# A change to a kernel

A Trainium2 kernel in Tile. Each change is traced through the code before it is run; then its result is given, and at the end why.

## The inputs

From the reference program:

~~~python
kernel_name = 'mk_seq_postln_d2_jaxref_r8_9fad40'
~~~

The reference program's inputs, by name, type and shape:

~~~text
L0_attn_x: float32 [32, 256, 128]
L0_attn_Wq: float32 [128, 128]
L0_attn_Wk: float32 [128, 128]
L0_attn_Wv: float32 [128, 128]
L0_attn_Wp: float32 [128, 128]
L0_attn_bp: float32 [128]
L0_attn_rel_embed: float32 [256, 128]
L0_ffn_router_w: float32 [128, 14]
L0_ffn_rms_w: float32 [14, 128]
L0_ffn_w1: float32 [14, 128, 256]
L0_ffn_w2: float32 [14, 256, 128]
L0_ffn_rms_w_s: float32 [2, 128]
L0_ffn_w1_s: float32 [2, 128, 256]
L0_ffn_w2_s: float32 [2, 256, 128]
L1_attn_ln1_g: float32 [128]
L1_attn_ln1_b: float32 [128]
L1_attn_Wk: float32 [128, 128]
L1_attn_Wv: float32 [128, 128]
L1_attn_Wr: float32 [128, 128]
L1_attn_Wo: float32 [128, 128]
L1_attn_time_decay: float32 [128]
L1_attn_time_first: float32 [128]
L1_attn_mix_k: float32 [128]
L1_attn_mix_v: float32 [128]
L1_attn_mix_r: float32 [128]
L1_attn_ln2_g: float32 [128]
L1_attn_ln2_b: float32 [128]
L1_attn_Wfk: float32 [128, 512]
L1_attn_Wfv: float32 [512, 128]
L1_attn_Wfr: float32 [128, 128]
L1_ffn_ln1_w: float32 [128]
L1_ffn_ln1_b: float32 [128]
L1_ffn_in_proj_w: float32 [384, 128]
L1_ffn_in_proj_b: float32 [384]
L1_ffn_out_proj_w: float32 [128, 128]
L1_ffn_out_proj_b: float32 [128]
L1_ffn_ln2_w: float32 [128]
L1_ffn_ln2_b: float32 [128]
L1_ffn_router_w: float32 [8, 128]
L1_ffn_w1: float32 [8, 128, 256]
L1_ffn_w2: float32 [8, 256, 128]
~~~

## The kernel

This version passes the check below. Parts that the changes do not touch are left out, as marked.

~~~python
import math
from contextlib import ExitStack
import concourse.bass as bass
import concourse.tile as tile
from concourse import mybir
from concourse.masks import make_identity
F32 = mybir.dt.float32
AF = mybir.ActivationFunctionType
ALU = mybir.AluOpType
AX = mybir.AxisListType
PSUM = bass.MemoryType.PSUM
P = 128
# ... lines 13 to 23 left out
class Kernel:
# ... lines 25 to 244 left out
    def rel_attention(self):
        nc, tc = self.nc, self.tc
        U = OCT * NH
        with ExitStack() as ctx:
# ... lines 249 to 502 left out
            def finish(o):
# ... lines 504 to 508 left out
                if o == 1:
                    while OCT - 1 not in prepared:
# ... lines 511 to 535 left out
            def background(n):
                while n > 0 and work:
                    steps = work.pop(0)
                    try:
                        next(steps)
# ... lines 541 to 546 left out
            with tc.manual_schedule(engines={mybir.EngineType.PE}):
                weighed = None
                for u in range(U + 2):
# ... lines 550 to 569 left out
                    if s is not None:
# ... lines 571 to 573 left out
                        for steps in sends * 2:
                            next(steps, None)
# ... lines 576 to 718 left out
        before = ps_pool.tile([P, T, e], F32, tag=tag, name="ps_before")
        nc.tensor.matmul(before, tri, both, start=True, stop=True)
# ... lines 721 to 777 left out
    ):
# ... lines 779 to 784 left out
        def load():
            g = next(numbers, None)
# ... lines 787 to 851 left out
        def run(ahead=None):
            while len(loaded) < 3:
# ... lines 854 to 940 left out
    def moe0(self):
# ... lines 942 to 949 left out
        def collect(i):
            o, n = i // 2, NT // 2
            first = n * (i % 2)
            x, t0 = self.X[o], NT * (o % 2)
            def add(k, t, y):
                nc.vector.scalar_tensor_tensor(
                    x[:, t, :], y, gate[k][:, NT * o + t : NT * o + t + 1],
                    x[:, t, :], ALU.mult, ALU.add,
                )
            waiting = []
            y = big("y")
            for u in range(n):
                t = first + u
                here = []
                for k in range(2):
                    self.gather(
                        y[:, 2 * u + k], self.slots0[o // 2][1],
                        wheres[o // 2][:, k, t0 + t : t0 + t + 1], o < 2,
                    )
                    here.append((k, t, y[:, 2 * u + k]))
                for w in waiting:
                    add(*w)
                waiting = here
                yield
            for w in waiting:
                add(*w)
            xs, ts = x[:, first : first + n], slice(n * i, n * (i + 1))
            self.again(self.scale1[:, ts], *self.norm_tiles(xs, xs, n, o < 2), n)
            yield
        with ExitStack() as ctx:
            wp = ctx.enter_context(tc.tile_pool(name="m_w", bufs=1))
            work = ctx.enter_context(tc.tile_pool(name="m_2", bufs=2))
            ps_t = ctx.enter_context(tc.tile_pool(name="m_t", bufs=3, space=PSUM))
            ps_h = ctx.enter_context(tc.tile_pool(name="m_h", bufs=3, space=PSUM))
            ps_y = ctx.enter_context(tc.tile_pool(name="m_y", bufs=2, space=PSUM))
            w = wp.tile([P, E, 512], F32, tag="w", name="w")
            w1 = wp.tile([P, 2, 256], F32, tag="w1", name="w1")
            w2 = wp.tile([P, 2, 2, D], F32, tag="w2", name="w2")
            for e in range(2):
                nc.sync.dma_start(out=w1[:, e, :], in_=ins["L0_ffn_w1_s"][e])
                nc.sync.dma_start(
                    out=w2[:, e], in_=ins["L0_ffn_w2_s"][e].rearrange("(k p) d -> p k d", p=P)
                )
                nc.gpsimd.tensor_scalar(
                    w1[:, e, :], w1[:, e, :], self.rms[:, 14 + e : 15 + e], None, ALU.mult
                )
            def load_routed():
                for e in range(E):
                    nc.sync.dma_start(out=w[:, e, 0:256], in_=ins["L0_ffn_w1"][e])
                    nc.sync.dma_start(
                        out=w[:, e, 256:512].rearrange("p (k d) -> p k d", d=D),
                        in_=ins["L0_ffn_w2"][e].rearrange("(k p) d -> p k d", p=P),
                    )
                    nc.gpsimd.tensor_scalar(
                        w[:, e, 0:256], w[:, e, 0:256], self.rms[:, e : e + 1], None, ALU.mult
                    )
            xhts = {}
            def turn(o):
                xh = big(f"xh{o}")
                r = self.rms0[:, NT * o : NT * (o + 1)]
                nc.gpsimd.tensor_mul(xh, self.X[o], bc(r.unsqueeze(2), [P, NT, D]))
                xht = xhts[o] = work.tile([P, NT, P], F32, tag="xht", name="xht")
                self.transposes(ps_t, "t", xh, lambda t0, ps: self.copy(xht[:, t0 : t0 + 4], ps))
            def shared(o, tiles=range(0, NT, 4)):
                for t0 in tiles:
                    for _ in self.experts(
                        (ps_h, ps_y, work),
                        xhts[o][:, t0 : t0 + 4].rearrange("p t n -> p (t n)"),
                        self.X[o][:, t0 : t0 + 4], None, w1, w2, 0, 2, AF.Silu,
                    ):
                        pass
            def routed(a):
                put, copy = ((nc.vector.tensor_copy, self.copy), (nc.scalar.copy, nc.scalar.copy))[a]
                with tc.manual_schedule(engines={mybir.EngineType.PE}):
                    self.sorted_experts(
                        (ps_t, ps_h, ps_y, work), *self.slots0[a], self.expert0[a], w, E,
                        AF.Silu, put, copy, (nc.vector, nc.scalar)[a], sent=self.sent0[a],
                    )[1]()
            turn(0)
            shared(0, (0, 4))
            for _ in self.route0(
                3, work, lambda: work.tile([P, 4, P], F32, tag="sxt", name="rxt"), ps_t, "t"
            ):
                pass
            consts = self.slot_constants(self.tiles(wp), E)
            for _ in self.slots0_of(1, consts, self.tiles(wp), ps_t, "t"):
                pass
            turn(1)
            for _ in self.send0(1, work):
                pass
            shared(0, (8, 12))
            load_routed()
            turn(2)
            shared(1)
            turn(3)
# ... lines 1045 to 1055 stand in the diff
        with ExitStack() as ctx:
            wp = ctx.enter_context(tc.tile_pool(name="r_w", bufs=1))
            two = ctx.enter_context(tc.tile_pool(name="r_2", bufs=2))
            ps_t = ctx.enter_context(tc.tile_pool(name="r_t", bufs=2, space=PSUM))
            ps_m = ctx.enter_context(tc.tile_pool(name="r_m", bufs=4, space=PSUM))
            ps_o = ctx.enter_context(tc.tile_pool(name="r_o", bufs=2, space=PSUM))
            c, m = self.r_cols, self.r_mats
            wfk, wo, wfv = m["Wfk"], m["Wo"], self.wfv
            ew = wp.tile([P, UB, N], F32, tag="ew", name="ew")
            nc.vector.tensor_copy(ew, bc(c["time_decay"].unsqueeze(2), [P, UB, N]))
            nc.vector.memset(ew[:, :, 0:1], 0.0)
            nt = {}
            for n in ("xn", "yn"):
# ... lines 1069 to 1075 stand in the diff
                def put(t0, ps):
                    u = t0 // 2
                    nc.scalar.activation(
                        out[:, u : u + 2, 1:],
                        ps.rearrange("p (b f) t -> p b (f t)", f=2), AF.Identity,
                        bias=b, scale=g,
                    )
                self.transposes(ps_t, "t", h, put)
                return out
            def tokens(i):
                u0 = UT * (i % 2)
                return self.X[i // 2][:, u0 : u0 + UT]
            flat = lambda t: t.rearrange("p b n -> p (b n)")
            class Unit:
                pass
            units = []
            for i in range(B // UB):
                q = Unit()
                q.i, q.x = i, tokens(i)
                units.append(q)
            def scaled(q):
                q.h = two.tile([P, UT, D], F32, tag="ln1", name="ln_h1", bufs=1)
                for t in range(UT):
                    s0 = UT * q.i + t
                    nc.scalar.mul(q.h[:, t, :], q.x[:, t, :], self.scale1[:, s0 : s0 + 1])
            def enter(q):
                q.xn = turned(q.i, "xn", q.h, c["ln1_g"], c["ln1_b"])
            def mixdot(q, n, u):
                ps = ps_m.tile([P, 2, N], F32, tag="m", name="ps_m")
                now, before = self.mixed[n]
                nc.tensor.matmul(ps, now, q.xn[:, u : u + 2, 1:], start=True, stop=False)
                nc.tensor.matmul(ps, before, q.xn[:, u : u + 2, 0:N], start=False, stop=True)
                return ps
            def time_mix(q):
                ek = two.tile([P, UB, N], F32, tag="ek", name="ek")
                ekv = two.tile([P, UB, N], F32, tag="ekv", name="ekv")
                rr = two.tile([P, UB, N], F32, tag="rr", name="rr")
                for u in range(0, UB, 2):
                    ps = mixdot(q, "k", u)
                    nc.scalar.activation(ek[:, u : u + 2, 1:], ps[:, :, 1:], AF.Exp)
                    nc.scalar.activation(
                        ek[:, u : u + 2, 0:1], ps[:, :, 0:1], AF.Exp, bias=c["time_first"]
                    )
                sb = two.tile([P, UB, N], F32, tag="sb", name="sb")
                nc.vector.tensor_tensor_scan(flat(sb), flat(ew), flat(ek), 0.0, ALU.mult, ALU.add)
                nc.vector.tensor_scalar(sb, sb, 1e-8, None, ALU.add)
                nc.vector.reciprocal(sb, sb)
                for u in range(0, UB, 2):
                    ps = mixdot(q, "v", u)
                    nc.vector.tensor_tensor(
                        ekv[:, u : u + 2, :], ek[:, u : u + 2, :], ps, ALU.mult
                    )
                for u in range(0, UB, 2):
                    ps = mixdot(q, "r", u)
                    nc.scalar.activation(rr[:, u : u + 2, :], ps, AF.Tanh, scale=0.5)
                sa = q.sa = two.tile([P, UB, N], F32, tag="sa", name="sa")
                nc.vector.tensor_tensor_scan(
                    flat(sa), flat(ew), flat(ekv), 0.0, ALU.mult, ALU.add
                )
                nc.vector.scalar_tensor_tensor(sa, rr, 1.0, sa, ALU.add, ALU.mult)
                nc.vector.tensor_tensor(sa, sa, sb, ALU.mult)
            def leave(q):
                y = q.y = two.tile([P, UT, D], F32, tag="y", name="y")
                for t0 in range(0, UT, 4):
                    ps = ps_o.tile([P, 4, D], F32, tag="o", name="ps_o")
                    for t in range(4):
                        b, f = divmod(t0 + t, 2)
                        nc.tensor.matmul(
                            ps[:, t, :], q.sa[:, b, P * f : P * (f + 1)], wo,
                            start=True, stop=True,
                        )
                    nc.vector.tensor_tensor(
                        y[:, t0 : t0 + 4], q.x[:, t0 : t0 + 4], ps, ALU.add
                    )
                q.mv, q.r = self.statistics(y, UT)
            def second_norm(q):
                h = two.tile([P, UT, D], F32, tag="ln2", name="ln_h2", bufs=1)
                self.apply(h, q.y, UT, q.mv, q.r)
                yn = q.yn = turned(q.i, "yn", h, c["ln2_g"], c["ln2_b"])
                q.ys = two.tile([P, UB, N], F32, tag="ys", name="ys")
                for u in range(0, UB, 2):
                    nc.gpsimd.tensor_add(
                        q.ys[:, u : u + 2], yn[:, u : u + 2, 1:], yn[:, u : u + 2, 0:N]
                    )
            def channel_mix(q):
                x, yn, ys = q.x, q.yn, q.ys
                nc.gpsimd.tensor_add(x, x, q.y)
                gate = two.tile([P, UT, D], F32, tag="gate", name="gate")
                for t0 in range(0, UT, 4):
                    ps = ps_o.tile([P, 4, D], F32, tag="o", name="ps_rr")
                    for t in range(4):
                        b, f = divmod(t0 + t, 2)
                        nc.tensor.matmul(
                            ps[:, t, :], yn[:, b, 1 + P * f : 1 + P * (f + 1)], m["Wfr"],
                            start=True, stop=True,
                        )
                    nc.scalar.activation(gate[:, t0 : t0 + 4], ps, AF.Tanh, scale=0.5)
                kks = []
                for u in range(0, UB, 2):
                    kk = two.tile([P, 4, 512], F32, tag="kk", name="kk")
                    for k in range(4):
                        ps = ps_m.tile([P, 2, N], F32, tag="m", name="ps_kk")
                        nc.tensor.matmul(
                            ps, wfk[:, P * k : P * (k + 1)], ys[:, u : u + 2, :],
                            start=True, stop=True,
                        )
                        nc.scalar.activation(
                            kk[:, k, :], ps.rearrange("p b t -> p (b t)"), AF.Relu
                        )
                        nc.scalar.activation(kk[:, k, :], kk[:, k, :], AF.Square)
                    kks.append(kk)
                for t0, kk in zip((0, 4), kks):
                    ps = ps_o.tile([P, 4, D], F32, tag="o", name="ps_f")
                    for t in range(4):
                        for k in range(4):
                            nc.tensor.matmul(
                                ps[:, t, :], kk[:, k, P * t : P * (t + 1)], wfv[:, k, :],
                                start=(k == 0), stop=(k == 3),
                            )
                    g4, x4 = gate[:, t0 : t0 + 4], x[:, t0 : t0 + 4]
                    nc.vector.scalar_tensor_tensor(g4, g4, 1.0, ps, ALU.add, ALU.mult)
                    nc.vector.tensor_tensor(x4, x4, g4, ALU.add)
                self.again(
                    self.scale2[:, UT * i : UT * (i + 1)], *self.norm_tiles(x, x, UT), UT
                )
            def late(n):
                for _ in range(n):
                    if self.late and next(self.late[0], "end") == "end":
                        self.late.pop(0)
            with tc.manual_schedule(engines={mybir.EngineType.PE, mybir.EngineType.Pool}):
                scaled(units[0])
                enter(units[0])
# ... lines 1208 to 1214 stand in the diff
                    if i + 1 < len(units):
                        time_mix(units[i + 1])
                    if i + 2 < len(units):
                        scaled(units[i + 2])
                    second_norm(q)
                    if i + 2 < len(units):
                        enter(units[i + 2])
                    late(3)
                    channel_mix(q)
                    late(3)
                    if i + 1 < len(units):
                        leave(units[i + 1])
        self.late_ctx.close()
    def seq_attention(self):
        nc, tc, ins = self.nc, self.tc, self.ins
        S = 32
        GP = 16
        full = [P, GP, 4, S]
        keep = self.ctx.enter_context(tc.tile_pool(name="keep", bufs=1))
        self.w1w2 = keep.tile([P, 8, 512], F32, tag="w1w2", name="w1w2")
        for e in range(8):
            nc.sync.dma_start(out=self.w1w2[:, e, 0:256], in_=ins["L1_ffn_w1"][e])
            nc.sync.dma_start(
                out=self.w1w2[:, e, 256:512].rearrange("p (k d) -> p k d", d=D),
                in_=ins["L1_ffn_w2"][e].rearrange("(k p) d -> p k d", p=P),
            )
        self.out_bias = keep.tile([1, D], F32, tag="out_bias", name="out_bias")
        nc.sync.dma_start(
            out=self.out_bias, in_=ins["L1_ffn_out_proj_b"].rearrange("(o c) -> o c", o=1)
        )
        self.ones_row = keep.tile([1, P], F32, tag="ones_row", name="ones_row")
        nc.gpsimd.memset(self.ones_row, 1.0)
        self.irev8 = self.iota_rev(8)
        self.slot_consts = self.slot_constants(self.tiles(keep), 8)
        self.chunks = [
            self.chunk(keep, 0, 0, range(OCT)), self.chunk(keep, 1, 1, range(OCT - 1)),
            self.chunk(keep, 2, 1, range(OCT - 1, OCT)),
        ]
        self.at = [keep.tile([P, P, S], F32, tag=f"at{hf}", name=f"at{hf}") for hf in range(2)]
        with ExitStack() as ctx:
            wp = ctx.enter_context(tc.tile_pool(name="s_w", bufs=1))
            one = ctx.enter_context(tc.tile_pool(name="s_1", bufs=1))
            two = ctx.enter_context(tc.tile_pool(name="s_2", bufs=2))
            ps_a = ctx.enter_context(tc.tile_pool(name="s_a", bufs=2, space=PSUM))
            ps_s = ctx.enter_context(tc.tile_pool(name="s_s", bufs=4, space=PSUM))
            ps_v = ctx.enter_context(tc.tile_pool(name="s_v", bufs=2, space=PSUM))
            mask = self.causal("mask32", S, -1e30, wp)
            mq = wp.tile([P, 4], F32, tag="mq", name="mq")
            nc.vector.tensor_reduce(
                mq, self.m16.rearrange("p (a b) -> p b a", b=4), AX.X, ALU.add
            )
            vts = []
            for i in range(2):
                vt = wp.tile([P, 4, 16, 4, HD + 1], F32, tag=f"vt{i}", name=f"vt{i}")
                nc.gpsimd.memset(vt.rearrange("p n h j d -> p (n h j d)"), 0.0)
                for j in range(4):
                    nc.gpsimd.memset(
                        vt[32 * j : 32 * j + 32, :, :, j, HD].rearrange("p n h -> p (n h)"), 1.0
                    )
                vts.append(vt)
            mqb = wp.tile([P, 4], F32, tag="mqb", name="mqb")
            nc.vector.tensor_scalar(mqb, mq, self.f_bias[:, 1:2], None, ALU.mult)
            c = self.f_cols
            wv = self.in_proj[:, 2 * P : 3 * P]
            def normed(hf, o):
                ht = self.at[hf]
                x = self.X[o].rearrange("p (b f) c -> p b f c", f=2)[:, :, hf, :]
                scale = self.scale2[:, NT * o : NT * (o + 1)].rearrange("p (b f) -> p b f", f=2)
                h = two.tile([P, OB, D], F32, tag="lnh", name="lnh")
                nc.gpsimd.tensor_mul(h, x, bc(scale[:, :, hf].unsqueeze(2), [P, OB, D]))
                for t0 in range(0, OB, 4):
                    ps = ps_a.tile([P, 4, P], F32, tag="a", name="ps_h")
                    for t in range(4):
                        nc.tensor.transpose(ps[:, t, :], h[:, t0 + t, :], self.ident)
                    s0 = OB * o + t0
                    self.affine(
                        ht[:, :, s0 : s0 + 4].rearrange("p n s -> p s n"),
                        ps, c["ln1_w"], c["ln1_b"],
                    )
            class Group:
# ... lines 1295 to 1391 left out
            with tc.manual_schedule(engines={mybir.EngineType.PE}):
                for o in range(OCT):
                    normed(0, o)
                for i in range(-2, len(todo) + 2):
# ... lines 1396 to 1400 left out
                    if i > half + 1:
                        next(steps, None)
# ... lines 1403 to 1410 left out
                    if i > half:
                        if next(steps, None) is None:
                            with tc.issue_after(last_sub.ins):
                                next(sends, None)
# ... lines 1415 to 1510 left out
    def sending(self, q, tiles):
        done, todo = q.sent, list(range(q.T))
        while todo:
# ... lines 1514 to 1565 left out
    def moe1(self):
        nc, tc = self.nc, self.tc
        with ExitStack() as ctx:
# ... lines 1569 to 1587 left out
            def take(steps, n=1):
                return [next(steps, None) for _ in range(n)][-1]
# ... lines 1590 to 1677 left out
~~~

## The check

Each version is built for the chip and then run in the instruction-level simulator with its race detector on. The run must end, and the outputs must be finite and agree with the reference within bounds. A version can fail by a data race, a semaphore race, a deadlock, NaN or inf, wrong values, a read of memory that it has not written, or a refusal by the build. The simulator fills memory that was never written with NaN and refuses most reads of bytes that still belong to an earlier tile. Tile gives a tile its slot at its first write; tiles of one tag take their slots in the order in which the code first writes them, while other ready work may be reordered; a deadlock over slots is found when the kernel is built. The race detector takes semaphore waits and drains, with what follows from them, as order. Queue order serves between TensorE's matmuls and transposes, except in the row-tile case below; on another engine it does not order a compute instruction's write after an earlier compute instruction's read, whatever the distance. It also counts as data races, when nothing orders them, two engines on one PSUM bank and 32-partition quadrant, reads included; two matmuls from different row tiles of one tiling mode into one bank and quadrant; and two Pool instructions in which different Q7 cores both read or both write the same 16 partitions, the cores being counted from each operand's start partition. A wait on an engine's compute instruction covers its earlier compute instructions. Most reads of SBUF or PSUM bytes last written under another tensor's name are refused, padding included.

## Change 1, to the kernel above

~~~diff
--- before.py
+++ after.py
@@ -1045,11 +1045,11 @@
             shared(2)
             shared(3)
             routed(0)
-            for i in range(4):
+            for i in range(2):
                 for _ in collect(i):
                     pass
             routed(1)
-        self.late = [collect(i) for i in range(4, 8)]
+        self.late = [collect(i) for i in range(2, 8)]
     def rwkv(self):
         nc, tc = self.nc, self.tc
         UB, UT = 4, 8
@@ -1069,7 +1069,7 @@
                 nt[n] = []
                 for i in range(2):
                     t = wp.tile([P, UB, N + 1], F32, tag=f"{n}{i}", name=f"{n}{i}")
-                    nc.gpsimd.memset(t[:, :, 0:1], 0.0)
+                    nc.vector.memset(t[:, :, 0:1], 0.0)
                     nt[n].append(t)
             def turned(i, which, h, g, b):
                 out = nt[which][i % 2]
@@ -1208,7 +1208,7 @@
                 time_mix(units[0])
                 scaled(units[1])
                 enter(units[1])
-                late(3)
+                late(9)
                 leave(units[0])
                 for i, q in enumerate(units):
                     late(3)
~~~

### Trace

1. Hunks in order.
 - `moe0`: the eager loop goes from `range(4)` to `range(2)`, and `self.late` goes from collects 4..7 to collects 2..7. This touches `self.X[o]`, the tile `y`, and columns of `self.scale1`.
 - `rwkv` setup: column 0 of `xn0/xn1/yn0/yn1` is zeroed by VectorE rather than Pool.
 - `rwkv` start: `late(3)` becomes `late(9)` before `leave(units[0])`.

2. Sizes. `shared(0, (0, 4))` and `shared(0, (8, 12))` split `range(0, NT, 4)`, so NT = 16. In `collect`, n = 8, matching UT = 8. `turn(0)` to `turn(3)` give four octs, and eight collects match eight units. Collect i updates `X[i // 2]`, half `i % 2`, and writes `scale1[:, 8i:8i+8]`. Unit i reads exactly these in `scaled`: `nc.scalar.mul(q.h[:, t, :], q.x[:, t, :], self.scale1[:, s0 : s0 + 1])`, with s0 = 8i + t.

3. Memset hunk. `nc.vector.memset(t[:, :, 0:1], 0.0)` writes fp32 SBUF, which is legal on VectorE. Each tile is made once, before any `turned`, and the activations write columns 1 onward. Column 0 is therefore still written under the same tile before `mixdot` and `second_norm` read it. Tile supplies the waits across engines. Closed.

4. Eager hunk. Does a collect moved behind `routed(1)` lose its source? Collects 2 and 3 have o = 1, so they read `self.slots0[0]`, produced by `routed(0)`; `routed(1)` is given `*self.slots0[1]`. No printed line there overwrites the first one. The bodies of `gather` and `norm_tiles` with `o < 2` true are left out, so their engine choice inside the Pool manual schedule stays open.

5. Cost of one collect in `late` calls. The loop yields 8 times, one per u. The ninth `next` runs the last `add(*w)` and `self.again(self.scale1[:, ts], ...)`, then yields. The tenth returns "end" and only then executes `self.late.pop(0)`. So each collect costs ten calls, and collect j has issued its writes after 10(j − 2) + 9 calls.

6. Supply. There are 9 calls before the loop. Each trip makes `late(3)` at its head and two more `late(3)` later, so 9 per trip. At `scaled(units[i + 2])` in trip i, only the head call of that trip has run, giving 9 + 9i + 3 = 12 + 9i calls. The demand for j = i + 2 is 10i + 9.

7. Trips by hand.
 - i = 0, unit 2: 12 calls against 9, met.
 - i = 1, unit 3: 21 against 19, met.
 - i = 2, unit 4: 30 against 29, met.
 - i = 3, unit 5: 39 against 39, met exactly.
 - i = 4, unit 6: 48 against 49, short by one.
 - i = 5, unit 7: 57 against 59, short by two.

8. Is the count at i = 4 an artefact? Collect 2 takes calls 1–10, 3 takes 11–20, 4 takes 21–30, 5 takes 31–40, and 6 starts at 41. Call 48 is its eighth `next`: it gathers u = 7 and adds u = 6. Call 49, in the second `late(3)` of that trip, would add u = 7 and call `again`. `scaled(units[6])` stands before it. The old version had 3 + 18 + 3 = 24 calls at unit 4 against 9, and at unit 6 had 42 against 29, so its margin agrees with passing.

9. What does that read meet? `scaled(units[6])` reads `scale1[:, 48:56]`. The printed writer of those columns is `collect(6)`'s `again`, not yet traced. Tile derives dependencies from accesses already traced, so the later write becomes a write after this read; it cannot feed the read. Tile 7 of the half also lacks its expert additions. For unit 7 at call 57, collect 7 (calls 51–60) has only issued its seventh step.

10. Does anything else fill those columns? No printed line does; the allocation of `scale1` and some earlier stages are left out. If nothing does, the bytes are unwritten, NaN-filled, and the ScalarE multiply takes them as its scale. If an earlier stage did write them, the result would be finite but wrong.

11. Remaining placement. `late(9)` precedes `leave(units[0])`, which reads unit 0's half, outside collect 2. Its Pool gathers sit in front of later Pool work but wait only on finished expert results as far as printed. No closed wait cycle is visible.

12. Weighing. The shortfall at trip 4 holds on every schedule, because it is fixed by trace order. It outranks the open helper bodies. Since it is a missing producer rather than an unordered pair, the forecast is a read of `scale1` columns 48 to 55 before they have been written, with NaN as the same fault's other face and wrong values only if a hidden line filled them.

Verdict before the run: it reads memory that it has not written, or goes out of bounds (chance of passing: 4 in 100).

### Result

The version read memory that it had not written, or went out of bounds.

~~~text
RuntimeError: Attempt to read data for sbuf tensor scale1_96 (id: 19) accessed memory that's uninitialized
~~~

## Trying a fix

Steps 7 to 9 found it: scale1_96 is `self.scale1`, unwritten where `scaled(units[6])` reads columns 48 to 55. Trip 4 lacks one call and trip 5 two. Two more calls before the loop meet both; `late(11)` supplies them and keeps collects 2 and 3 late.

~~~diff
--- before.py
+++ after.py
@@ -1209,5 +1209,5 @@
                 scaled(units[1])
                 enter(units[1])
-                late(9)
+                late(11)
                 leave(units[0])
                 for i, q in enumerate(units):
~~~

With eleven calls first, the head of trip i has 14 + 9i calls against 10i + 9: 50 against 49 at trip 4, 59 against 59 at trip 5. Earlier trips keep more margin. Collect 3's first gathers now precede `leave(units[0])`; its `y` slot waits only on work already traced. The left-out bodies of `gather` and `norm_tiles`, and the lifetime of the first half's `gate` and `wheres`, remain the main risk; the arithmetic outweighs it. Chance of passing: 86 in 100.

The patched version passed the check.

The pass confirms that `late(11)` closes the shortfall and that the shortened eager loop and VectorE memset pass beside it; the patched version was not run on a chip. It cures the fault. It gives up a little of the spread: one more call is spent on a pop and collect 3's first step comes before `leave(units[0])`. Unit 7 has no call to spare. By the count, the head `late(3)` made `late(4)`, with `late(9)` kept, would also do, untested.

## Why change 1 failed

The deciding rule is trace order: Tile derives a dependency from accesses already traced, so a write traced after a read can only wait for it, never feed it. That comes from the code and Tile's tracking of accesses. Before the change only collects 4 to 7 were late, so even with six fewer calls before the loop the supply was enough: 42 calls against 29 at unit 6, and 51 against 39 at unit 7.

A chip would be harmed too (not run): the code shows unit 6 scaled by bytes `again` had not written, and tile 7 read before its expert additions.

The trace in hindsight. The forecast was right, by the real cause. Steps 5 to 8 decided it, and their counts hold when recounted, as do 24 against 9 and 42 against 29 for the earlier kernel.

Step 10 left open whether a hidden line filled `scale1`; the message closes that. It names the tensor but no columns; columns 48 to 55 come from the count. Step 11's "Pool gathers" rests on the left-out body of `gather`, and step 4 on left-out helpers. The patched version passes with the shortened eager loop and the VectorE memset kept and `late(9)` raised to `late(11)`, so in the simulator neither of the two kept hunks shows a second fault.

To carry over. When work moves from an eager loop to a generator drained by a fixed number of steps, count the call that only meets the end and compare supply with demand at every consumer up to the last, since a deficit of one per trip can stay hidden by the initial head start.
